# Tail scheduling in the expert phases: order of the last stores against the next segment's first loads, and a split gather and combine for the final batch

A Trainium2 kernel in raw Bass, reviewed for correctness before it was run.

## The reference

~~~python
import numpy as np
import jax
import jax.numpy as jnp
def _softmax(x, axis=-1):
    return jax.nn.softmax(x, axis=axis)
def _gelu(x):
    return jax.nn.gelu(x, approximate=True)
def _silu(x):
    return jax.nn.silu(x)
def _sigmoid(x):
    return jax.nn.sigmoid(x)
def _layernorm(x, axis=-1, eps=1e-05):
    m = jnp.mean(x, axis=axis, keepdims=True)
    v = jnp.var(x, axis=axis, keepdims=True)
    return (x - m) / jnp.sqrt(v + eps)
def _scatter_add(tgt, idx, src, axis=0):
    return tgt.at[idx].add(src)
def _segment_sum(src, seg, n):
    return jax.ops.segment_sum(src, seg, n)
kernel_name = 'mk_hybrid_d1_jaxref_r8_e7793c'
def setup_inputs(seed: int=0):
    np.random.seed(seed)
    _w = jnp.asarray
    def _L0_attn_a_setup():
        import jax, jax.numpy as jnp
        import numpy as np
        D_MODEL = 128
        D_QK = 128
        NUM_HEADS = 16
        HEAD_DIM = D_QK // NUM_HEADS
        V_DIM = D_MODEL // NUM_HEADS
        B, S = (2, 256)
        key = jax.random.key(seed)
        ks = jax.random.split(key, 9)
        sc = 0.02
        return {'x': jax.random.normal(ks[0], (B, S, D_MODEL), dtype=jnp.float32), 'Wqk': jax.random.normal(ks[1], (D_MODEL, 2 * D_QK), dtype=jnp.float32) * sc, 'bqk': jax.random.normal(ks[2], (2 * D_QK,), dtype=jnp.float32) * sc, 'Wv': jax.random.normal(ks[3], (D_MODEL, D_MODEL), dtype=jnp.float32) * sc, 'bv': jax.random.normal(ks[4], (D_MODEL,), dtype=jnp.float32) * sc, 'Wn': jax.random.normal(ks[5], (D_MODEL, NUM_HEADS), dtype=jnp.float32) * sc, 'bn': jax.random.normal(ks[6], (NUM_HEADS,), dtype=jnp.float32) * sc, 'Wo': jax.random.normal(ks[7], (D_MODEL, D_MODEL), dtype=jnp.float32) * sc, 'bo': jax.random.normal(ks[8], (D_MODEL,), dtype=jnp.float32) * sc}
    _L0_attn_a_in = _L0_attn_a_setup()
    def _L0_attn_b_setup():
        import jax, jax.numpy as jnp
        import numpy as np
        D_MODEL = 128
        N_HEADS = 16
        key = jax.random.key(seed)
        ks = jax.random.split(key, 9)
        B, L, D = (4, 256, D_MODEL)
        s = 1.0 / np.sqrt(D)
        return {'x': jax.random.normal(ks[0], (B, L, D), dtype=jnp.float32), 'wq': jax.random.normal(ks[1], (D, D), dtype=jnp.float32) * s, 'bq': jnp.zeros((D,), dtype=jnp.float32), 'wk': jax.random.normal(ks[2], (D, D), dtype=jnp.float32) * s, 'bk': jnp.zeros((D,), dtype=jnp.float32), 'wv': jax.random.normal(ks[3], (D, D), dtype=jnp.float32) * s, 'bv': jnp.zeros((D,), dtype=jnp.float32), 'wo': jax.random.normal(ks[4], (D, D), dtype=jnp.float32) * s, 'bo': jnp.zeros((D,), dtype=jnp.float32)}
    _L0_attn_b_in = _L0_attn_b_setup()
    def _L0_ffn_setup():
        import math
        import jax, jax.numpy as jnp
        from jax import lax
        import numpy as np
        E = 16
        K = 2
        CF = 1.25
        key = jax.random.key(seed)
        k0, k1, k2, k3, k4 = jax.random.split(key, 5)
        B, S, D, H = (2, 256, 128, 128)
        scale = 0.02
        return {'x': jax.random.normal(k0, (B, S, D), dtype=jnp.float32), 'router_w': jax.random.normal(k1, (D, E), dtype=jnp.float32) * scale, 'gate_w': jax.random.normal(k2, (E, D, H), dtype=jnp.float32) * scale, 'up_w': jax.random.normal(k3, (E, D, H), dtype=jnp.float32) * scale, 'down_w': jax.random.normal(k4, (E, H, D), dtype=jnp.float32) * scale}
    _L0_ffn_in = _L0_ffn_setup()
    _d = {'L0_attn_a_x': _L0_attn_a_in['x'], 'L0_attn_a_Wqk': _L0_attn_a_in['Wqk'], 'L0_attn_a_bqk': _L0_attn_a_in['bqk'], 'L0_attn_a_Wv': _L0_attn_a_in['Wv'], 'L0_attn_a_bv': _L0_attn_a_in['bv'], 'L0_attn_a_Wn': _L0_attn_a_in['Wn'], 'L0_attn_a_bn': _L0_attn_a_in['bn'], 'L0_attn_a_Wo': _L0_attn_a_in['Wo'], 'L0_attn_a_bo': _L0_attn_a_in['bo'], 'L0_attn_b_wq': _L0_attn_b_in['wq'], 'L0_attn_b_bq': _L0_attn_b_in['bq'], 'L0_attn_b_wk': _L0_attn_b_in['wk'], 'L0_attn_b_bk': _L0_attn_b_in['bk'], 'L0_attn_b_wv': _L0_attn_b_in['wv'], 'L0_attn_b_bv': _L0_attn_b_in['bv'], 'L0_attn_b_wo': _L0_attn_b_in['wo'], 'L0_attn_b_bo': _L0_attn_b_in['bo'], 'L0_ffn_router_w': _L0_ffn_in['router_w'], 'L0_ffn_gate_w': _L0_ffn_in['gate_w'], 'L0_ffn_up_w': _L0_ffn_in['up_w'], 'L0_ffn_down_w': _L0_ffn_in['down_w']}
    _x0 = _d['L0_attn_a_x']
    _d['L0_attn_a_x'] = jax.random.normal(jax.random.fold_in(jax.random.key(seed), 1), (16, 512, 128), dtype=_x0.dtype)
    del _x0
    return _d
def reference(L0_attn_a_x, L0_attn_a_Wqk, L0_attn_a_bqk, L0_attn_a_Wv, L0_attn_a_bv, L0_attn_a_Wn, L0_attn_a_bn, L0_attn_a_Wo, L0_attn_a_bo, L0_attn_b_wq, L0_attn_b_bq, L0_attn_b_wk, L0_attn_b_bk, L0_attn_b_wv, L0_attn_b_bv, L0_attn_b_wo, L0_attn_b_bo, L0_ffn_router_w, L0_ffn_gate_w, L0_ffn_up_w, L0_ffn_down_w):
    def _L0_attn_a_ref(x, Wqk, bqk, Wv, bv, Wn, bn, Wo, bo):
        import jax, jax.numpy as jnp
        import numpy as np
        D_MODEL = 128
        D_QK = 128
        NUM_HEADS = 16
        HEAD_DIM = D_QK // NUM_HEADS
        V_DIM = D_MODEL // NUM_HEADS
        B, S = (2, 256)
        b, s, _ = x.shape
        qk = x @ Wqk + bqk
        v = x @ Wv + bv
        n = x @ Wn + bn
        qk = qk.reshape(b, s, 2, NUM_HEADS, HEAD_DIM)
        q, k = (qk[:, :, 0], qk[:, :, 1])
        v = v.reshape(b, s, NUM_HEADS, V_DIM)
        scores = jnp.einsum('bthd,bshd->bhts', q, k)
        mask = jnp.tril(jnp.ones((s, s), dtype=scores.dtype))
        n_exp = jnp.exp(jnp.transpose(n, (0, 2, 1)))
        attn = scores * mask / n_exp[:, :, :, None]
        ctx = jnp.einsum('bhts,bshd->bthd', attn, v)
        ctx = ctx.reshape(b, s, D_MODEL)
        return ctx @ Wo + bo
    def _L0_attn_b_ref(x, wq, bq, wk, bk, wv, bv, wo, bo):
        import jax, jax.numpy as jnp
        import numpy as np
        D_MODEL = 128
        N_HEADS = 16
        B, L, D = x.shape
        H = N_HEADS
        d_k = D // H
        scale = 1.0 / np.sqrt(d_k).astype(np.float32)
        def proj(w, b):
            return (x @ w.T + b).reshape(B, L, H, d_k).transpose(0, 2, 1, 3)
        Q = proj(wq, bq)
        K = proj(wk, bk)
        V = proj(wv, bv)
        scores = jnp.einsum('bhqd,bhkd->bhqk', Q, K) * scale
        u = min(L, max(1, int(np.log(L))))
        top_u = jax.lax.top_k(scores.max(axis=-1), u)[1]
        q_sel = jnp.take_along_axis(Q, top_u[..., None], axis=2)
        attn = jax.nn.softmax(jnp.einsum('bhud,bhkd->bhuk', q_sel, K) * scale, axis=-1)
        ctx = jnp.einsum('bhuk,bhkd->bhud', attn, V)
        bi = jnp.arange(B)[:, None, None]
        hi = jnp.arange(H)[None, :, None]
        padded = jnp.zeros((B, H, L, d_k), dtype=x.dtype).at[bi, hi, top_u].set(ctx)
        out = padded.transpose(0, 2, 1, 3).reshape(B, L, D)
        return out @ wo.T + bo
    def _L0_ffn_ref(x, router_w, gate_w, up_w, down_w):
        import math
        import jax, jax.numpy as jnp
        from jax import lax
        import numpy as np
        E = 16
        K = 2
        CF = 1.25
        B, S, D = x.shape
        xf = x.reshape(-1, D)
        T = B * S
        capacity = max(1, math.ceil(T * K / E * CF))
        Cbuf = K * capacity
        logits = xf @ router_w
        probs = jax.nn.softmax(logits, axis=-1)
        w, idx = lax.top_k(probs, K)
        oh = jax.nn.one_hot(idx, E, dtype=w.dtype)
        rank = jnp.cumsum(oh, axis=0) - oh
        myrank = jnp.sum(rank * oh, axis=-1)
        keep = myrank < capacity
        w = jnp.where(keep, w, 0.0)
        flat_e = idx.reshape(-1)
        flat_w = w.reshape(-1)
        keep_f = keep.reshape(-1)
        tok = jnp.repeat(jnp.arange(T, dtype=jnp.int32), K)
        ohk = jax.nn.one_hot(flat_e, E, dtype=jnp.int32) * keep_f[:, None].astype(jnp.int32)
        pos = jnp.cumsum(ohk, axis=0) - ohk
        slot = jnp.sum(pos * ohk, axis=-1)
        e_idx = jnp.where(keep_f, flat_e, E)
        dispatch = jnp.full((E + 1, Cbuf), T, dtype=jnp.int32).at[e_idx, slot].set(tok)
        wbuf = jnp.zeros((E + 1, Cbuf), dtype=w.dtype).at[e_idx, slot].set(flat_w)
        dispatch = dispatch[:E]
        wbuf = wbuf[:E]
        x_pad = jnp.concatenate([xf, jnp.zeros((1, D), xf.dtype)], axis=0)
        xe = x_pad[dispatch]
        gate = jnp.einsum('ecd,edh->ech', xe, gate_w)
        up = jnp.einsum('ecd,edh->ech', xe, up_w)
        hidden = jax.nn.silu(gate) * up
        out = jnp.einsum('ech,ehd->ecd', hidden, down_w)
        out = out * wbuf[:, :, None]
        combined = jnp.zeros((T + 1, D), dtype=xf.dtype).at[dispatch.reshape(-1)].add(out.reshape(-1, D))
        return combined[:T].reshape(B, S, D)
    x = L0_attn_a_x
    x = x + _L0_attn_a_ref(_layernorm(x, axis=-1), L0_attn_a_Wqk, L0_attn_a_bqk, L0_attn_a_Wv, L0_attn_a_bv, L0_attn_a_Wn, L0_attn_a_bn, L0_attn_a_Wo, L0_attn_a_bo)
    x = x + _L0_ffn_ref(_layernorm(x, axis=-1), L0_ffn_router_w, L0_ffn_gate_w, L0_ffn_up_w, L0_ffn_down_w)
    x = x + _L0_attn_b_ref(_layernorm(x, axis=-1), L0_attn_b_wq, L0_attn_b_bq, L0_attn_b_wk, L0_attn_b_bk, L0_attn_b_wv, L0_attn_b_bv, L0_attn_b_wo, L0_attn_b_bo)
    x = x + _L0_ffn_ref(_layernorm(x, axis=-1), L0_ffn_router_w, L0_ffn_gate_w, L0_ffn_up_w, L0_ffn_down_w)
    return x
_drawn_inputs = setup_inputs
def setup_inputs(seed=0):
    import zlib
    import numpy as np
    out = dict(_drawn_inputs(seed))
    spreads = {'L0_attn_b_bq': (0.0, 0.609),
     'L0_attn_b_bk': (0.0, 0.601),
     'L0_attn_b_bv': (0.0, 0.743),
     'L0_attn_b_bo': (0.0, 0.1)}
    factors = {'L0_attn_a_bn': 8.0,
     'L0_attn_a_bo': 2.681,
     'L0_ffn_router_w': 8.0,
     'L0_ffn_gate_w': 8.0,
     'L0_ffn_up_w': 8.0,
     'L0_ffn_down_w': 8.0}
    for name, (base, spread) in spreads.items():
        noise = np.random.default_rng([zlib.crc32(name.encode()), seed]).standard_normal(out[name].shape)
        drawn = base * np.exp(spread * noise) if base else spread * noise
        out[name] = jnp.asarray(drawn.astype(out[name].dtype))
    for name, factor in factors.items():
        out[name] = (out[name] * factor).astype(out[name].dtype)
    return out
~~~

## The kernel before

This version passed the check below.

Parts that the change does not touch are left out, as marked.

~~~python
from contextlib import ExitStack
import concourse.bass as bass
from concourse import mybir
F32 = mybir.dt.float32
BF16 = mybir.dt.bfloat16
I32 = mybir.dt.int32
U32 = mybir.dt.uint32
ALU = mybir.AluOpType
ACT = mybir.ActivationFunctionType
AX = mybir.AxisListType
P = 128
D = 128
H = 16
DH = D // H
GH = 4
NG = H // GH
E = 16
K = 2
B = 16
SEQ = 512
TB = SEQ // P
T = B * SEQ
NT = T // P
CAP = -(-T * K * 5 // (E * 4))
UT = 2
UR = UT * P
SPAN = K * CAP + UR
GU = 2
GT = GU * UT
NX = 4
HALFB = B // 2
FIRST = (0, HALFB, 0, HALFB)
LAST = (HALFB, B, HALFB, B)
END = (HALFB, B, B + HALFB, 2 * B)
UNITS = -(-(HALFB * SEQ * K // UR + E - 1) // (GU * NX)) * GU * NX
GRP = UNITS // GU
DUMMY = E * SPAN
UNSENT = DUMMY + UR
ZROW = UNITS * UR
MID = B // 2
TOPU = 6
QG = P // NG
UA = TB * NG
RING = 3
PAIRS = TB * H // 2
HALF = SEQ // 2
LOWEST = -3.0e38
SLOTU = 8
EPS = 1e-5
SCALE = float(DH) ** -0.5
CALLS = B + 3
LNMAX = -(-K * CAP // UR)
NF = 3
def build(nc, w, out):
    ctx = ExitStack()
    with ctx:
        def sb(name, shape, dt=F32):
            return ctx.enter_context(nc.sbuf_tensor(name, shape, dt))
        def pb(name):
            return ctx.enter_context(nc.psum_tensor(name, [P, 512], F32))
        def sem(name):
            return ctx.enter_context(nc.semaphore(name))
        dispA = nc.dram_tensor("dispA", [DUMMY + UR, D], F32).ap()
        dispB = nc.dram_tensor("dispB", [DUMMY + UR, D], F32).ap()
        disp = (dispA, dispB)
        ybufA = nc.dram_tensor("ybufA", [ZROW + P, D], F32).ap()
        ybufB = nc.dram_tensor("ybufB", [ZROW + P, D], F32).ap()
# ... lines 68 to 182 left out
        qTs = [sb(f"qT{h}", [P, SEQ]) for h in range(2)]
        kTs = [sb(f"kT{h}", [P, SEQ + HALF]) for h in range(2)]
        xnb = [xna, *(sb(f"xnb{r}", [P, TB, D]) for r in range(1, 4))]
        xsel = sb("xsel", [P, P])
        xctx = sb("xctx", [P, P])
        voutb = sb("voutb", [P, D])
        vbias = sb("vbias", [P, P])
        pT = [sb(f"pT{n}", [P, GH, P]) for n in range(2 * NG)]
        selT, sel, aexp, aexpT = pT[0], *(t[:, :, :].rearrange("p a b -> p (a b)") for t in pT[1:4])
        rel = [t[:, :, :].rearrange("p (q a) b -> p q (a b)", q=2) for t in pT[4:4 + RING]]
        toks = [sb(f"tok{h}", [P, TB, 2 * D]) for h in range(2)]
        VSTEP = D + DH
        stm = [sb(f"stm{c}", [P, D]) for c in range(TB - 1)]
        ctxT = sb("ctxT", [P, SEQ])
        smax = [sb(f"smax{h}", [P, TB, H]) for h in range(2)]
        mT = sb("mT", [H, SEQ])
        m8 = sb("m8", [H, SLOTU])
        m8i = sb("m8i", [H, SLOTU], U32)
        m8f = sb("m8f", [H, SLOTU])
        idg = sb("idg", [H, H, SLOTU])
        idc = sb("idc", [P, 1])
        qsel = sb("qsel", [P, P])
        amax = sb("amax", [P, 1])
        aneg = sb("aneg", [P, 1])
        asum = sb("asum", [P, 1])
        ainv = sb("ainv", [P, 1])
        cxm = sb("cxm", [P, P])
        cwo = sb("cwo", [P, D])
        pair = [ctx.enter_context(nc.psum_tensor(f"pair{i}", [P, 2, 512], F32)) for i in range(RING)]
        bank = [pb(f"bank{i}") for i in range(2)] + [pair[i // 2][:, i % 2, :] for i in range(2 * RING)]
        names = ("w_in w_in2 vm_zero consts1 consts2 consts3 headof_done qbias_done ms0 ms1 wnr x_in0 x_in1 bias_added " + " ".join(f"{k}_{n}" for k in ("att", "ffn") for n in "xn_ready tp_done xT_ready".split()) + " stats moments rs rstd_ready "
                 ""
                 "x1_ready logits_done lmax_done lsub_done lexp_done lsum_done linv_done top_done topi_done topf_done oneh_done "
                 "rank_done rkoh_done rk_done ohnew_done ohsum_done keep_done sbase_done soff_done sval_done sgo_done slots_ready "
                 "w_ready sent0 sent1 counts_done tb table_done tables zeroed stored_all "
                 "xe_in0 xe_in1 xe_tp xeT_ready unit_w_ready gu_done silu_done hid_done y_done y_ready xe_in2 xe_in3 y_out0 y_out1 "
                 "slg_ready got0 got1 comb0 combined "
                 "n_done q_done k_done kv_done einv_ready qT_ready turns_ready kT_ready lefts past_done stats2 unit_w_act tok_ready vm_ready pv_done sc_done pT_ready state_done stm_ready ctxT_ready o_done "
                 "bproj_done qm_ready bkT_ready selrow_done xsel_done att_scaled ffn_scaled xselq_ready xctx_done xctx_ready bsc_done relu_done bmax_done kdiff_done vbias_done vout_done voutb_done mT_done mTs_done m8_done m8i_done m8f_done idg_done "
                 "idx_done idc_done sel_done qsel_done qsel_ready att_done amax_done aneg_done aexp_done aeT_done aeT_ready cx_done cx_ready "
                 "cw_done ainv_done cw_ready bo_done x_out settled fetched")
        s = {n: sem(n) for n in names.split()}
        block = ctx.enter_context(nc.Block())
        def tiles_of(b):
            return bass.ds(b * TB, TB)
        x_b = w["x"].rearrange("b (t p) d -> b p t d", p=P)
        out_b = out.rearrange("b (t p) d -> b p t d", p=P)
        WLOADS = 20
        def settle(eng):
            eng.sem_inc(s["settled"], 1)
        AHEAD = 16
        def each_batch(eng, body):
            body(0, 0, 0, last=False)
            with eng.Fori(0, B // 2 - 2) as i:
                body(2 * i + 1, i, 1)
                body(2 * i + 2, i + 1, 0)
            body(B - 3, B // 2 - 2, 1)
            body(B - 2, B // 2 - 1, 0, fetch=False)
            body(B - 1, B // 2 - 1, 1, next=False, fetch=False)
        def each_batch_b(eng, body):
            body(0, 0, 0, last=False, before=False)
            body(1, 0, 1, before=False)
            for i in range(B // 2 - 2):
                body(2 * i + 2, i + 1, 0)
                body(2 * i + 3, i + 1, 1)
            body(B - 2, B // 2 - 1, 0, fetch=False)
            body(B - 1, B // 2 - 1, 1, next=False, fetch=False)
        def each_four(eng, body):
            body(0, 0, 0, 0, last=False, before=False)
            body(1, 0, 1, 1, before=False)
            for i in range(B // 4 - 1):
                for k in range(4):
                    body(4 * i + 2 + k, 2 * i + 1 + k // 2, k % 2, (2 + k) % 4)
# ... lines 256 to 278 left out
        def _(sp):
# ... lines 280 to 294 left out
            def x_ahead(i, h):
                sp.wait_ge(s[f"x_in{h}"], (i + 1) * 16)
                sp.dma_start(xs[:, tiles_of(2 * i + 2 + h), :], x_b[2 * i + 2 + h]).then_inc(s[f"x_in{h}"], 16)
            for h in range(2):
                x_ahead(0, h)
            for dst, src in ((f_w[:, :, 0:D], w["f_gate"].rearrange("e d h -> d e h")),
                             (f_w[:, :, D:2 * D], w["f_up"].rearrange("e d h -> d e h")),
                             (f_w[:, :, 2 * D:3 * D], w["f_down"].rearrange("e d h -> d e h")),
                             (b_wq[:, :], w["b_wqT"]), (b_wk[:, :], w["b_wkT"]),
                             (b_wv[:, :], w["b_wvT"]), (b_wo[:, :], w["b_woT"]),
                             (cols[:, 3:4], w["b_bq"].rearrange("(p a) -> p a", a=1)),
                             (cols[:, 4:5], w["b_bk"].rearrange("(p a) -> p a", a=1)),
                             (cols[:, 6:7], w["b_bv"].rearrange("(p a) -> p a", a=1)),
                             (b_bo[:, :], w["b_bo"].rearrange("(a n) -> a n", a=1).to_broadcast([P, D]))):
                sp.dma_start(dst, src).then_inc(s["w_in2"], 16)
            with sp.Fori(1, B // 2 - 1) as i:
                for h in range(2):
                    x_ahead(i, h)
            sp.wait_ge(s["consts1"], 1)
            for area in disp:
                sp.dma_start(area[DUMMY:DUMMY + UR, :].rearrange("(p a) d -> p (a d)", a=UT), zeros[:, :]).then_inc(s["zeroed"], 16)
            for y in ybuf:
                sp.dma_start(y[ZROW:ZROW + P, :], zeros[:, 0:D]).then_inc(s["zeroed"], 16)
            for e in range(E):
                sp.wait_ge(s["sc_done"], e // 2 * UA + e % 2 * (UA // 2) + 1)
                sp.dma_start(dispB[e * SPAN:(e + 1) * SPAN, :].rearrange("(p a x) d -> p a (x d)", p=P, x=UT),
                             zeros[:, :].unsqueeze(1).to_broadcast([P, SPAN // UR, UT * D])).then_inc(s["zeroed"], 16)
            def load(seg, g):
                r = g % NX
                if g >= NX:
                    sp.wait_ge(s["xe_tp"], seg * GRP + g - NX + 1)
                rows = nc.values_load_multi_w_load_instructions(
                    table[seg % 2][0:1, g * GU:g * GU + GU], engines=[mybir.EngineType.SP], min_val=0, max_val=DUMMY)[1]
                for u in range(GU):
                    sp.dma_start(xe[seg % 2][r][:, UT * u:UT * (u + 1), :], disp[seg % 2][bass.ds(rows[u], UR), :].rearrange(
                        "(p a) d -> p a d", a=UT)).then_inc(s[f"xe_in{r}"], 16)
            def begin(seg):
                if seg % 2 == 0:
                    sp.wait_ge(s["zeroed"], 16 * (4 + E + E * (seg // 2)))
                    clear_tails(sp, seg, range(E))
                sp.wait_ge(s["tables"], 2 * (seg + 1))
                sp.wait_ge(s["zeroed"], 16 * (4 + E + E * (seg // 2 + 1)))
                for h in range(2):
                    sp.wait_ge(s[f"sent{h}"], 16 * TB * K * END[seg] // 2)
                if seg < 2:
                    sp.wait_ge(s["sc_done"], UA * (B - 1 + seg))
                else:
                    sp.wait_ge(s["bsc_done"], 2 * PAIRS * (B - 1 + seg % 2))
                for r in range(NX):
                    load(seg, r)
            def experts(seg):
                def store(g):
                    sp.wait_ge(s["y_ready"], g + 2 + seg * GRP)
                    at = g * GU * UR
                    sp.dma_start(ybuf[seg % 2][at:at + GU * UR, :].rearrange("(u p a) d -> p u (a d)", p=P, a=UT),
                                 ye[g % 2][:, :, :].rearrange("p (u a) d -> p u (a d)", a=UT)).then_inc(s[f"y_out{g % 2}"], 16)
                for g in range(GRP):
                    if g + NX < GRP:
                        load(seg, g + NX)
                    if g >= 2:
                        store(g - 2)
                if seg % 2 == 0:
                    begin(seg + 1)
                for g in (GRP - 2, GRP - 1):
                    store(g)
            begin(0)
            experts(0)
            experts(1)
            begin(2)
            experts(2)
            experts(3)
            for i in range(B):
                sp.wait_ge(s["combined"], i + 1 + B)
                sp.dma_start(out_b[i], xs[:, tiles_of(i), :]).then_inc(s["x_out"], 16)
            sp.wait_ge(s["x_out"], 16 * B)
        @block.gpsimd
        def _(pool):
            pool.memset(ident[:, :], 0.0)
            pool.memset(ones[:, :], 1.0)
            pool.memset(onesb[:, :], 1.0)
            pool.memset(zeros[:, :], 0.0).then_inc(s["consts1"], 1)
            pool.memset(block8[:, :], 1.0)
            pool.memset(causal[:, :], 1.0)
            pool.memset(before[:, :], 1.0)
            pool.memset(headrow[:, :, :], 0.0)
            pool.memset(headpos[:, :, :], 0.0)
            pool.memset(ohsum[:, :], 0.0)
            pool.memset(vmyg[:, :], 0.0).then_inc(s["vm_zero"], 1)
            pool.memset(m8f[:, :], -1.0)
            pool.memset(mhalf[:, :], -0.5)
            for k in range(K):
                pool.memset(ksign[:, :, k], 2.0 * k - 1.0)
                pool.memset(kbase[:, :, k], float(CAP - 1 + k - UNSENT)).then_inc(s["ms0"], 1)
            pool.wait_ge(s["ms0"], K)
            pool.affine_select(out=ident[:, :], in_=ident[:, :], compare_op=ALU.not_equal, fill=1.0, base=0,
                               pattern=[[-1, P]], channel_multiplier=1)
            pool.affine_select(out=causal[:, :], in_=causal[:, :], compare_op=ALU.is_ge, fill=0.0, base=0,
                               pattern=[[1, P]], channel_multiplier=-1)
            pool.affine_select(out=before[:, :], in_=before[:, :], compare_op=ALU.is_ge, fill=0.0, base=-1,
                               pattern=[[1, P]], channel_multiplier=-1)
            pool.affine_select(out=headrow[:, :, :], in_=headrow[:, :, :], compare_op=ALU.not_equal, fill=1.0, base=0,
# ... lines 396 to 412 left out
            iota(ebase[:, :], CAP, [[SPAN, E]], 0).then_inc(s["consts2"], 1)
            def send(g, i, h, tiles=range(TB)):
                if 0 in tiles:
                    pool.wait_ge(s["slots_ready"], g + 1)
                area = disp[second(g)]
                if g == HALFB and 0 in tiles:
                    pool.wait_ge(s["zeroed"], 16 * (4 + E))
                for j in tiles:
                    for k in range(K):
                        pool.indirect_dma_start(
# ... lines 423 to 425 left out
            def places(b, g, h):
                cols = slice(b * TB * K, (b + 1) * TB * K)
                pool.wait_ge(s["rk_done"], g + 2)
                if g >= 2:
                    pool.wait_ge(s[f"sent{h}"], 16 * TB * K * (g // 2))
                if second(g):
                    pool.wait_ge(s["lefts"], 2 * nth_second(g) + 2)
                    pool.tensor_tensor(past_cap[:, :, :], rank[:, :, :], left[:, :, :], ALU.subtract).then_inc(s["past_done"], 1)
                    pool.wait_ge(s["past_done"], nth_second(g) + 1)
                    pool.tensor_scalar(keep[:, :, :], past_cap[:, :, :], 0.0, None, ALU.is_lt)
                else:
                    pool.tensor_scalar(keep[:, :, :], rank[:, :, :], float(CAP), None, ALU.is_lt)
                pool.tensor_tensor(soff[:, :, :], rank[:, :, :], ksign[:, :, :], ALU.mult).then_inc(s["soff_done"], 1)
                pool.wait_ge(s["sbase_done"], g + 1)
                pool.wait_ge(s["soff_done"], g + 1)
                pool.tensor_tensor(sgo[:, :, :], sbase[:, :, :], soff[:, :, :], ALU.add).then_inc(s["sgo_done"], 1)
                pool.tensor_tensor(wts[:, cols].rearrange("p (t k) -> p t k", k=K), topw[:, :, :], keep[:, :, :], ALU.mult)
                pool.wait_ge(s["sgo_done"], g + 1)
                pool.tensor_tensor(sval[:, :, :], sgo[:, :, :], keep[:, :, :], ALU.mult).then_inc(s["sval_done"], 1)
                pool.tensor_copy(expt[:, cols].rearrange("p (t k) -> p t k", k=K), topf[:, :, :])
                pool.wait_ge(s["sval_done"], g + 1)
                pool.tensor_scalar(sli[h][:, :].rearrange("p (t k) -> p t k", k=K), sval[:, :, :], float(UNSENT), None,
                                   ALU.add).then_inc(s["slots_ready"], 1)
                pool.tensor_scalar(sent_at[:, cols].rearrange("p (t k) -> p t k", k=K), sval[:, :, :], float(UNSENT), None,
                                   ALU.add).then_inc(s["w_ready"], 1)
            def norm_scale(call, W):
                pool.wait_ge(s["moments"], call + 1)
                if call < CALLS:
                    pool.wait_ge(s["att_xn_ready"], min(call, B))
                    pool.wait_ge(s["ffn_xn_ready"], max(call - 3, 0))
                else:
                    pool.wait_ge(s["ffn_xn_ready"], B)
                pool.tensor_scalar(lnv[:, 0:W], mv[:, 0:W, 1], EPS, None, ALU.add).then_inc(s["rs"], 1)
                pool.tensor_scalar(negm[:, 0:W], mv[:, 0:W, 0], -1.0, None, ALU.mult)
                pool.wait_ge(s["rs"], 2 * call + 1)
                pool.tensor_tensor(rstd[:, 0:W], lnv[:, 0:W], mhalf[:, 0:W], ALU.pow).then_inc(s["rs"], 1)
                pool.wait_ge(s["rs"], 2 * call + 2)
                pool.tensor_tensor(nmr[:, 0:W], negm[:, 0:W], rstd[:, 0:W], ALU.mult).then_inc(s["rstd_ready"], 1)
            def fetch(g, h, rows=range(TB * K)):
                if 0 in rows:
                    pool.wait_ge(s["slg_ready"], g + 1)
                    settle(pool)
                for j in rows:
                    pool.indirect_dma_start(
                        out=yg[h][:, j, :], out_offset=None, in_=ybuf[second(g)],
                        in_offset=bass.IndirectOffsetOnAxis(ap=slg[h][:, j:j + 1], axis=0),
                    ).then_inc(s[f"got{h}"], 16)
            def add_bias(b, g, row):
                pool.wait_ge(s["att_xn_ready"], g + 1)
                xb = xs[:, tiles_of(b), :]
                pool.tensor_tensor(xb, xb, row[:, :].unsqueeze(1).to_broadcast([P, TB, D]), ALU.add).then_inc(s["bias_added"], 1)
            pool.wait_ge(s["w_in"], 16 * 13)
            def copies(seg, g):
                at = seg * GRP + g
                if g == 0:
                    pool.wait_ge(s["tables"], 2 * (seg + 1))
                    pool.wait_ge(s["w_in2"], 16 * 11)
                if at >= NX:
                    pool.wait_ge(s["y_done"], at - NX + 1)
                ex = weights_of(mybir.EngineType.Pool, seg, g, 1)
                for u in range(GU):
                    last = pool.tensor_copy(unit_w[g % NX][:, u, :], f_w[:, bass.ds(ex[u], 1), :].rearrange("p a n -> p (a n)"))
                last.then_inc(s["unit_w_ready"], 1)
            def masked_v(b, h, c, first=False):
                pool.wait_ge(s["tok_ready"], 2 * b + 2)
                if not first:
                    pool.wait_ge(s["pv_done"], (b - 1) * UA + GH * (c + 1))
                dst = vm[:, c, :].rearrange("p (j x) -> p j x", x=VSTEP)[:, :, 0:D].rearrange(
                    "p j (g y) -> p j g y", y=GH * DH)[:, :, :, 0:DH]
                src = toks[h][:, c, D:2 * D].rearrange("p (g j d) -> p j g d", g=NG, j=GH)
                pool.tensor_copy(dst, src).then_inc(s["vm_ready"], 1)
            def attention_a(b, u, h, last=True, next=True, fetch=True, before=True):
                if last:
                    for c in range(TB):
                        masked_v(b, h, c)
                if not next:
                    for g in range(NX):
                        copies(0, g)
                def send_rest(j, n):
                    if b >= 4:
                        pool.wait_ge(s["pT_ready"], b * UA + n)
                        send(b - 4, (b - 4) // 2, h, (j,))
                send_rest(1, 1)
# ... lines 509 to 523 left out
            each_batch_b(pool, attention_a)
            def send_beside(g, i, h, group, tiles=range(TB)):
                for n, j in enumerate(tiles):
                    pool.wait_ge(s["xe_tp"], group + n)
                    send(g, i, h, (j,))
# ... lines 529 to 537 left out
            def stored(seg):
                for h in range(2):
                    pool.wait_ge(s[f"y_out{h}"], AHEAD + 16 * (seg + 1) * GRP // 2)
            for g in range(NX):
                copies(1, g)
# ... lines 543 to 594 left out
                if fetch_:
                    norm_scale(att_call(b + 2), TB)
                    normed(b + 2, b + 2 + B, xnb[(x + 2) % 4], "att", 0, att_call(b + 2))
                send_tile(26, 2)
                add_bias(b, b + B, b_bo)
                send_tile(29, 3)
            norm_scale(CALLS, TB)
            normed(0, B, xnb[0], "att", 0, CALLS)
            norm_scale(CALLS + 1, TB)
            normed(1, B + 1, xnb[1], "att", 0, CALLS + 1)
            key_differences(0, 0)
            each_four(pool, lambda b, u, h, x, last=True, next=True, fetch=True, before=True: body(b, u, h, x, last, next, fetch, before))
            def send_beside(g, i, h, group, tiles=range(TB)):
                for n, j in enumerate(tiles):
                    pool.wait_ge(s["xe_tp"], 2 * GRP + group + n)
                    send(g, i, h, (j,))
            norm_scale(ffn_call(B - 2), TB)
            normed(B - 2, 2 * B - 2, xnf[(2 * B - 2) % NF], "ffn", 0, ffn_call(B - 2))
            places(B - 3, 2 * B - 3, 1)
            selected_rows(B - 1)
            send_beside(2 * B - 3, B - 2, 1, 3)
            places(B - 2, 2 * B - 2, 0)
            send_beside(2 * B - 2, B - 1, 0, 9, (0, 1))
            norm_scale(ffn_call(B - 1), TB)
            normed(B - 1, 2 * B - 1, xnf[(2 * B - 1) % NF], "ffn", 0, ffn_call(B - 1))
            send_beside(2 * B - 2, B - 1, 0, 13, (2, 3))
            places(B - 1, 2 * B - 1, 1)
            send_beside(2 * B - 1, B - 1, 1, 17)
            for g in range(NX):
                copies(3, g)
            stored(2)
            fetch(B, 0)
            fetch(B + 1, 1)
            for b in range(2, B):
                if b == HALFB:
                    stored(3)
                fetch(B + b, b % 2)
        @block.scalar
        def _(act):
            act.wait_ge(s["w_in"], 16 * 13)
            act.activation(a_wnr[:, :].rearrange("p (h d) -> p h d", h=H),
                           a_wn[:, :].unsqueeze(2).to_broadcast([P, H, DH]), ACT.Copy).then_inc(s["wnr"], 1)
            act.activation(cols[:, 2:3], cols[:, 5:6], ACT.Copy, scale=-1.0).then_inc(s["wnr"], 1)
            act.wait_ge(s["wnr"], 2)
            def turned(n, kind, dst, src=bank[0]):
                act.wait_ge(s[kind + "_tp_done"], n + 1)
                act.activation(dst[:, :], src[:, :], ACT.Copy).then_inc(s[kind + "_xT_ready"], 1)
            def apply_norm(b, n, dst, kind, q, call):
                act.wait_ge(s["rstd_ready"], call + 1)
                if kind == "ffn" and n >= NF:
                    act.wait_ge(s[f"sent{(n - NF) % 2}"], 16 * TB * K * ((n - NF) // 2 + 1))
                for j in range(TB):
                    at = q * TB + j
                    last = act.activation(dst[:, j, :], xs[:, b * TB + j, :], ACT.Identity, bias=nmr[:, at:at + 1],
                                          scale=rstd[:, at:at + 1])
                last.then_inc(s[kind + "_xn_ready"], 1)
            def route_exp(g):
                act.wait_ge(s["lsub_done"], g + 1)
                act.activation(lexp[:, :, :], lsub[:, :, :], ACT.Exp).then_inc(s["lexp_done"], 1)
            act.wait_ge(s["consts3"], 1)
            def log_scale(b):
                act.wait_ge(s["n_done"], b + 1)
                act.activation(einv[:, :], bank[3][:, :], ACT.Exp, bias=cols[:, 2:3], scale=-1.0).then_inc(s["einv_ready"], 1)
            def keys_turns(b, h):
                act.wait_ge(s["k_done"], b + 1)
                act.activation(kTs[h][:, 0:SEQ], bank[3][:, :], ACT.Identity, bias=cols[:, 1:2]).then_inc(s["kT_ready"], 1)
                act.wait_ge(s["qT_ready"], b + 1)
                for j in range(GH):
                    last = act.activation(apart[h][:, j, :], qTs[h][:, :], ACT.Copy, scale=inturn[:, j:j + 1])
                last.then_inc(s["turns_ready"], 1)
            def context_a(b):
                act.wait_ge(s["pv_done"], b * UA + UA)
                act.activation(ctxT[:, :], bank[1][:, :], ACT.Copy).then_inc(s["ctxT_ready"], 1)
# ... lines 668 to 693 left out
            def experts(seg, pieces=None):
                base, G = seg * GRP, GRP
                def xT(g):
                    act.wait_ge(s["xe_tp"], g + 1 + base)
# ... lines 698 to 817 left out
        def _(dve):
# ... lines 819 to 826 left out
            dve.wait_ge(s["w_in"], 16 * 13)
            def batch_stats(q, b, tiles=range(TB)):
                for j in tiles:
                    last = dve.bn_stats(st[:, q * TB + j, :], xs[:, b * TB + j, :])
                return last
# ... lines 832 to 933 left out
            def attention_a(b, u, h, last=True, next=True, fetch=True, before=True):
                call = b + 2
                W = TB * (int(last) + int(fetch))
# ... lines 937 to 995 left out
            def table_counts(seg, at):
                new = at[:, 0:K * E].rearrange("p (k e) -> p k e", k=K)
                dve.wait_ge(s["counts_done"], seg + 1)
                if seg % 2:
                    link(dve.tensor_tensor(cnt[:, :, :], new, capleft[:, :, :], ALU.min))
                else:
                    link(dve.tensor_scalar(cnt[:, :, :], new, float(CAP), None, ALU.min))
                dve.memset(ohsum[:, :], 0.0)
# ... lines 1004 to 1062 left out
            def experts(seg, pieces=None):
                base, G = seg * GRP, GRP
                def hidden(g):
                    h = g % 2
# ... lines 1067 to 1081 left out
            def indices(b, h):
                dve.tensor_copy(slg[h][:, :], slots[:, bass.ds(b * TB * K, TB * K)]).then_inc(s["slg_ready"], 1)
            def add_choice(b, h, k, done, tiles=range(TB)):
                for j in tiles:
                    xb = xs[:, b * TB + j, :]
                    last = dve.scalar_tensor_tensor(out=xb, in0=yg[h][:, K * j + k, :],
                                                    scalar=wts[:, bass.ds((b * TB + j) * K + k, 1)], in1=xb,
                                                    op0=ALU.mult, op1=ALU.add)
                if TB - 1 in tiles:
                    last.then_inc(done, 1)
            def add_first(b, h, tiles=range(TB)):
                if 0 in tiles:
                    dve.wait_ge(s[f"got{h}"], (b // 2 + 1) * 16 * TB * K)
                add_choice(b, h, 0, s["comb0"], tiles)
            def add_second(b, h, tiles=range(TB)):
                if 0 in tiles:
                    dve.wait_ge(s["comb0"], b + 1)
                add_choice(b, h, 1, s["combined"], tiles)
            def chain_a(g):
                b = B - 1
# ... lines 1102 to 1142 left out
            def start_b(g):
# ... lines 1144 to 1147 left out
                if g == 7:
                    dve.wait_ge(s["combined"], 1)
                    norm(CALLS, 0)
                if g == 12:
                    dve.wait_ge(s["voutb_done"], 1)
                    dve.wait_ge(s["combined"], 2)
                    norm(CALLS + 1, 1)
            experts(0, chain_a)
# ... lines 1156 to 1208 left out
            def body(b, u, h, x, last=True, next=True, fetch=True, before=True):
                for n in range(PAIRS):
# ... lines 1211 to 1248 left out
                    if fetch and n == 22:
                        dve.wait_ge(s["combined"], b + 3)
                        dve.wait_ge(s["moments"], att_call(b + 2))
                        batch_stats(0, b + 2, (0, 1))
# ... lines 1253 to 1301 left out
                if 11 <= g < 14:
                    table_slots(2, (g - 11,))
                if g == 14:
                    route_max(b + B, bank[0])
                if g == 15:
                    route_top(b + B)
                if g == 16:
                    route_ranks(b + B, bank[0])
                if g == 17:
                    table_counts(3, bank[0])
                if g == 18:
                    table_starts(3)
                    table_rows(3)
                if g == 19:
                    table_copy(3, bank[0])
                if g == 20:
                    indices(0, 0)
                    indices(1, 1)
            def add_all(b, parts=range(2)):
                h = b % 2
                if 0 in parts:
                    dve.wait_ge(s[f"got{h}"], ((B + b) // 2 + 1) * 16 * TB * K)
                    add_choice(b, h, 0, s["comb0"], range(TB))
                if 1 in parts:
                    dve.wait_ge(s["comb0"], b + B + 1)
                    add_choice(b, h, 1, s["combined"], range(TB))
                    if b + 2 < B:
                        indices(b + 2, h)
            EARLY = (GRP - 4) // 3
            def second_pieces(g):
                if g < 3:
                    table_slots(3, (g,))
                if g >= 5 and (g - 5) % 3 < 2 and (g - 5) // 3 < EARLY:
                    add_all((g - 5) // 3, ((g - 5) % 3,))
            experts(2, pieces)
            experts(3, second_pieces)
            for b in range(EARLY, B):
                add_all(b)
        @block.tensor
        def _(pe):
            def turn(n, kind, src, dst=bank[0]):
                pe.wait_ge(s[kind + "_xn_ready"], n + 1)
                for j in range(TB):
                    last = pe.transpose(dst[:, j * P:(j + 1) * P], src[:, j, :], ident[:, :])
                last.then_inc(s[kind + "_tp_done"], 1)
            def logits(g, lg):
                pe.wait_ge(s["ffn_xT_ready"], g + 1)
                for j in range(TB):
                    last = pe.matmul(lg[:, j * E:(j + 1) * E], xfT[:, j * P:(j + 1) * P], rt_w[:, :], start=True, stop=True)
                last.then_inc(s["logits_done"], 1)
            def ranks(g, lg):
                pe.wait_ge(s["oneh_done"], g + 1)
                KE = K * E
                rk = lg[:, P:2 * P]
                pe.matmul(rk.rearrange("p (t n) -> p t n", n=KE), onesb[:, :],
                          ohsum[:, :].unsqueeze(1).to_broadcast([P, TB, KE]), start=True, stop=False)
                for j in range(TB - 1):
                    pe.matmul(lg[:, P + (j + 1) * KE:2 * P].rearrange("p (t n) -> p t n", n=KE), onesb[:, :],
                              oneh[:, j, :, :].rearrange("p k e -> p (k e)").unsqueeze(1).to_broadcast([P, TB - 1 - j, KE]),
                              start=False, stop=False)
                pe.matmul(rk, before[:, :], oneh[:, :, :, :].rearrange("p t k e -> p (t k e)"), start=False,
                          stop=True).then_inc(s["rank_done"], 1)
            pe.wait_ge(s["consts3"], 1)
            pe.wait_ge(s["wnr"], 1)
            pe.wait_ge(s["w_in"], 16 * 13)
            def project_n(b):
                pe.wait_ge(s["att_xT_ready"], b + 1)
                pe.matmul(bank[3][:, :], a_wnr[:, :], xnT[:, :], start=True, stop=True).then_inc(s["n_done"], 1)
            def project_q(b):
                pe.matmul(bank[0][:, :], a_wq[:, :], xnT[:, :], start=True, stop=True).then_inc(s["q_done"], 1)
            def project_k(b):
                pe.wait_ge(s["einv_ready"], b + 1)
                pe.matmul(bank[3][:, :], a_wk[:, :], xnT[:, :], start=True, stop=True).then_inc(s["k_done"], 1)
            def project_kv(b, half):
                if half:
                    pe.wait_ge(s["tok_ready"], 2 * b + 1)
                else:
                    pe.wait_ge(s["kT_ready"], b + 1)
                for j in range(2):
# ... lines 1381 to 1391 left out
            def state(b, h, c):
                if c:
                    pe.wait_ge(s["stm_ready"], b * (TB - 1) + c)
                else:
                    pe.wait_ge(s["tok_ready"], 2 * b + 2)
                pe.matmul(bank[2][:, 0:D], toks[h][:, c, 0:D], toks[h][:, c, D:2 * D], start=(c == 0), stop=True,
# ... lines 1398 to 1418 left out
            def attention_a(b, u, h, last=True, next=True, fetch=True, before=True):
# ... lines 1420 to 1465 left out
                if next:
                    project_kv(b + 1, 1)
                else:
                    pe.wait_ge(s["x1_ready"], b)
                    turn(b - 1, "ffn", xnf[(b - 1) % NF])
# ... lines 1471 to 1488 left out
            def experts(seg, pieces=None):
                base, G = seg * GRP, GRP
                if seg == 0:
                    pe.wait_ge(s["w_in2"], 16 * 11)
# ... lines 1493 to 1499 left out
                def gate_up(g):
# ... lines 1501 to 1503 left out
                    if g >= NX:
                        pe.wait_ge(s["unit_w_act"], seg * (GRP - NX) + g - NX + 1)
                    for k in range(2):
                        for u in range(GU):
# ... lines 1508 to 1610 left out
            def body(b, u, h, x, last=True, next=True, fetch=True, before=True):
                pe.wait_ge(s["bkT_ready"], b + 1)
                pe.wait_ge(s["kdiff_done"], b + 1)
                for n in range(PAIRS):
# ... lines 1615 to 1646 left out
                    if before and n == 23:
                        if next:
                            pe.wait_ge(s["bkT_ready"], b + 2)
                        else:
                            pe.wait_ge(s["mTs_done"], b)
                        turn(b - 2 + B, "ffn", xnf[(b - 2 + B) % NF])
# ... lines 1653 to 1660 left out
                    if b in (MID + 2, MID + 3) and n == 30:
                        pe.wait_ge(s["lsub_done"], b + B - 1)
                        if b == MID + 2:
                            counts(2, bank[0])
                        else:
                            table_rows(2, bank[0])
                    if last and n == 31:
# ... lines 1668 to 1678 left out
            experts(1, start_b)
            pe.wait_ge(s["y_ready"], 2 * GRP + 1)
            each_four(pe, body)
            def pieces(g):
# ... lines 1683 to 1729 left out
_NAMES = {"x": "L0_attn_a_x", "a_Wv": "L0_attn_a_Wv", "a_bv": "L0_attn_a_bv",
# ... lines 1731 to 1734 left out
_TURNED = {"b_wqT": "L0_attn_b_wq", "b_wkT": "L0_attn_b_wk", "b_wvT": "L0_attn_b_wv", "b_woT": "L0_attn_b_wo"}
def kernel(**inputs):
# ... lines 1737 to 1744 left out
    w = {n: nc.dram_tensor("in_" + n, a.shape, mybir.dt.from_np(a.dtype), kind="ExternalInput").ap() for n, a in arrays.items()}
    out = nc.dram_tensor("out", (B, SEQ, D), F32, kind="ExternalOutput").ap()
# ... lines 1747 to 1750 left out
~~~

## The change

The change shortens two tails. On SP, the waits that open the next expert segment move into `ready`, and that segment's first four loads are interleaved with the last three stores of the current segment, so its first two loads can go out sooner. For the last batch, the gather of the final token tile signals its own semaphore `got_end`. VectorE can then add both expert choices for the first three tiles while that last gather is still in flight, and finish the remaining tile afterwards.

~~~diff
--- before.py
+++ after.py
@@ -215,9 +215,9 @@
                  "x1_ready logits_done lmax_done lsub_done lexp_done lsum_done linv_done top_done topi_done topf_done oneh_done "
                  "rank_done rkoh_done rk_done ohnew_done ohsum_done keep_done sbase_done soff_done sval_done sgo_done slots_ready "
                  "w_ready sent0 sent1 counts_done tb table_done tables zeroed stored_all "
                  "xe_in0 xe_in1 xe_tp xeT_ready unit_w_ready gu_done silu_done hid_done y_done y_ready xe_in2 xe_in3 y_out0 y_out1 "
-                 "slg_ready got0 got1 comb0 combined "
+                 "slg_ready got0 got1 got_end comb0 combined "
                  "n_done q_done k_done kv_done einv_ready qT_ready turns_ready kT_ready lefts past_done stats2 unit_w_act tok_ready vm_ready pv_done sc_done pT_ready state_done stm_ready ctxT_ready o_done "
                  "bproj_done qm_ready bkT_ready selrow_done xsel_done att_scaled ffn_scaled xselq_ready xctx_done xctx_ready bsc_done relu_done bmax_done kdiff_done vbias_done vout_done voutb_done mT_done mTs_done m8_done m8i_done m8f_done idg_done "
                  "idx_done idc_done sel_done qsel_done qsel_ready att_done amax_done aneg_done aexp_done aeT_done aeT_ready cx_done cx_ready "
                  "cw_done ainv_done cw_ready bo_done x_out settled fetched")
@@ -327,9 +327,9 @@
                     table[seg % 2][0:1, g * GU:g * GU + GU], engines=[mybir.EngineType.SP], min_val=0, max_val=DUMMY)[1]
                 for u in range(GU):
                     sp.dma_start(xe[seg % 2][r][:, UT * u:UT * (u + 1), :], disp[seg % 2][bass.ds(rows[u], UR), :].rearrange(
                         "(p a) d -> p a d", a=UT)).then_inc(s[f"xe_in{r}"], 16)
-            def begin(seg):
+            def ready(seg):
                 if seg % 2 == 0:
                     sp.wait_ge(s["zeroed"], 16 * (4 + E + E * (seg // 2)))
                     clear_tails(sp, seg, range(E))
                 sp.wait_ge(s["tables"], 2 * (seg + 1))
@@ -339,25 +339,34 @@
                 if seg < 2:
                     sp.wait_ge(s["sc_done"], UA * (B - 1 + seg))
                 else:
                     sp.wait_ge(s["bsc_done"], 2 * PAIRS * (B - 1 + seg % 2))
+            def begin(seg):
+                ready(seg)
                 for r in range(NX):
                     load(seg, r)
             def experts(seg):
                 def store(g):
                     sp.wait_ge(s["y_ready"], g + 2 + seg * GRP)
                     at = g * GU * UR
                     sp.dma_start(ybuf[seg % 2][at:at + GU * UR, :].rearrange("(u p a) d -> p u (a d)", p=P, a=UT),
                                  ye[g % 2][:, :, :].rearrange("p (u a) d -> p u (a d)", a=UT)).then_inc(s[f"y_out{g % 2}"], 16)
-                for g in range(GRP):
+                for g in range(GRP - 1):
                     if g + NX < GRP:
                         load(seg, g + NX)
                     if g >= 2:
                         store(g - 2)
                 if seg % 2 == 0:
-                    begin(seg + 1)
-                for g in (GRP - 2, GRP - 1):
-                    store(g)
+                    ready(seg + 1)
+                    load(seg + 1, 0)
+                    load(seg + 1, 1)
+                store(GRP - 3)
+                if seg % 2 == 0:
+                    load(seg + 1, 2)
+                store(GRP - 2)
+                if seg % 2 == 0:
+                    load(seg + 1, 3)
+                store(GRP - 1)
             begin(0)
             experts(0)
             experts(1)
             begin(2)
@@ -460,17 +469,17 @@
                 pool.wait_ge(s["rs"], 2 * call + 1)
                 pool.tensor_tensor(rstd[:, 0:W], lnv[:, 0:W], mhalf[:, 0:W], ALU.pow).then_inc(s["rs"], 1)
                 pool.wait_ge(s["rs"], 2 * call + 2)
                 pool.tensor_tensor(nmr[:, 0:W], negm[:, 0:W], rstd[:, 0:W], ALU.mult).then_inc(s["rstd_ready"], 1)
-            def fetch(g, h, rows=range(TB * K)):
+            def fetch(g, h, rows=range(TB * K), end=()):
                 if 0 in rows:
                     pool.wait_ge(s["slg_ready"], g + 1)
                     settle(pool)
                 for j in rows:
                     pool.indirect_dma_start(
                         out=yg[h][:, j, :], out_offset=None, in_=ybuf[second(g)],
                         in_offset=bass.IndirectOffsetOnAxis(ap=slg[h][:, j:j + 1], axis=0),
-                    ).then_inc(s[f"got{h}"], 16)
+                    ).then_inc(s["got_end" if j in end else f"got{h}"], 16)
             def add_bias(b, g, row):
                 pool.wait_ge(s["att_xn_ready"], g + 1)
                 xb = xs[:, tiles_of(b), :]
                 pool.tensor_tensor(xb, xb, row[:, :].unsqueeze(1).to_broadcast([P, TB, D]), ALU.add).then_inc(s["bias_added"], 1)
@@ -627,9 +636,9 @@
             fetch(B + 1, 1)
             for b in range(2, B):
                 if b == HALFB:
                     stored(3)
-                fetch(B + b, b % 2)
+                fetch(B + b, b % 2, end=range(K * (TB - 1), K * TB) if b == B - 1 else ())
         @block.scalar
         def _(act):
             act.wait_ge(s["w_in"], 16 * 13)
             act.activation(a_wnr[:, :].rearrange("p (h d) -> p h d", h=H),
@@ -1334,10 +1343,19 @@
                 if g >= 5 and (g - 5) % 3 < 2 and (g - 5) // 3 < EARLY:
                     add_all((g - 5) // 3, ((g - 5) % 3,))
             experts(2, pieces)
             experts(3, second_pieces)
-            for b in range(EARLY, B):
+            for b in range(EARLY, B - 1):
                 add_all(b)
+            def add_tiles(b, tiles):
+                add_choice(b, b % 2, 0, s["comb0"], tiles)
+                if TB - 1 in tiles:
+                    dve.wait_ge(s["comb0"], b + B + 1)
+                add_choice(b, b % 2, 1, s["combined"], tiles)
+            dve.wait_ge(s["got1"], B * 16 * TB * K - 16 * K)
+            add_tiles(B - 1, range(TB - 1))
+            dve.wait_ge(s["got_end"], 16 * K)
+            add_tiles(B - 1, (TB - 1,))
         @block.tensor
         def _(pe):
             def turn(n, kind, src, dst=bank[0]):
                 pe.wait_ge(s[kind + "_xn_ready"], n + 1)
~~~

## The check

The check is the build for the chip, then a run in the instruction-level simulator with its race detector on. The run must end, and the outputs must be finite and agree with the reference within bounds. The ways it can end:

A. it passes
B. a data race: two accesses to the same memory (SBUF, PSUM or DRAM) that nothing orders, a PSUM bank conflict among them
C. a semaphore race: a wait that different increments can meet, or an increment or clear that is not ordered with a wait and can change what the wait sees
D. deadlock or hang: instructions wait on each other for ever, whether the build finds the cycle, the simulator stops, or the run times out
E. NaN or inf turns up in an output or on the way
F. wrong values: finite, but they differ from the reference by more than the check allows
G. a read of memory that was never written or still holds another tile's data, or an access out of bounds
H. the build refuses the kernel: no space, an operand or instruction that the hardware rules do not allow, or a check of the builder such as low-precision accumulation
I. the chip stops the program with an error

## The review, before the run

**SP loop.** GRP is 24 and NX is 4. The shortened loop `for g in range(GRP - 1)` still issues loads 4..23 (g up to 19) and stores 0..20. Stores 21, 22 and 23 follow, so every store is issued once and in the old order. The y_out0/y_out1 totals are unchanged.

**xe buffers.** Loads for seg+1 write `xe[(seg+1) % 2]`, the other parity from the running segment. That parity's earlier readers are covered by the sc_done or bsc_done wait kept in `ready`. Safe.

**xe_in semaphores.** These are shared across segments, so a new load must not satisfy a wait meant for group 20..23.
- Loads 0 and 1 follow the y_ready wait of store 20, load 2 follows store 21, and load 3 follows store 22.
- This needs PE to have taken in group g+1 before the output of group g is ready.
- The old code issued all four loads after store 21, which needed a lead of two groups, and it passed. The new order asks for less.

**Deadlock at `ready(seg + 1)`.** It now stands before store 21 instead of after it.
- Reuse of ye for group 23 needs store 21, so the tables must not depend on that group.
- In segment 2 the visible `pieces` finish `table_copy(3, bank[0])` at g == 19, and the last sends wait for xe_tp of at most 2*GRP+20. Both come early enough.
- The body of `chain_a` is not shown. A similar placement makes a cycle unlikely.

**Gather counts.** got1 receives 16 odd batches × 8 rows × 16 = 2048, less two rows × 16 for the final tile, which is 2016. The wait `B * 16 * TB * K - 16 * K` is 2048 − 32 = 2016. Rows 6 and 7 go to got_end, which reaches 32 = 16*K. `K * j + k` with j = 3 gives rows 6 and 7. The preceding odd batch waits for 1920. All match.

**comb0 and combined counts.** `add_choice` increments only when TB-1 is in tiles, so the three-tile call adds nothing and the one-tile call adds one to each. The final values are 32 and 32, so SP's last `combined` wait is met and covers the earlier tiles.

**The doubtful place: `add_tiles(B - 1, range(TB - 1))`.**
- The first `add_choice` writes `xs[:, b * TB + j, :]` for j = 0, 1, 2 through `out=xb`.
- The second `add_choice` reads the same three slices as `in1=xb` and writes them again.
- The only wait between them is under `if TB - 1 in tiles:`, which is false for this call. No DVE instruction in this stretch increments any semaphore either. Nothing but queue order separates a write of xs from the read and rewrite three instructions later.

`add_all` always waited on `comb0` between the two choices, although the accesses to one tile were at least four instructions apart. `add_second` does the same. Elsewhere DVE waits on its own `combined` before `batch_stats`, Pool waits on its own `sgo_done`, and ACT waits on its own `wnr`. The kernel consistently treats program order as insufficient.

The Trainium skill's VectorE page says the drain between VectorE instructions does not make a same-engine read-after-write safe. It also reports that one intervening operation removed the stale read in its measurement, so the values might come out right on silicon. A race detector needs an ordering edge, and tiles 0..2 have none. Tile 3 has its `comb0` wait and is fine.

A repair would put an increment on the last first-choice instruction of the three-tile piece and wait for it before the second choice.

**Numerics.** Each tile gets the same two additions in the same order, with the same wts and yg indices. No shape or dtype changes.

Least trust: the missing wait between the two choices on tiles 0..2.

Chances: A 13%, B 76%, C 4%, D 4%, E 0.5%, F 1.5%, G 0.5%, H 0.5%, I 0%.

Forecast: B

## The result

The version failed with a data race.

~~~text
RaceCondition: Single-core race (core 0)
READ(xs) without proper synchronization with prior op WRITE(xs) which is DVE instruction #4439, but this READ is only synchronized with DVE instructions through #4434.
Prior Instruction I-19906 : DVE TensorScalarPtr wait:S[got1]>=2016 out=[dt.float32@xs_set+7680:[[8192, 128], [1, 128]]] in=[dt.float32@vmyg_set+1024:[[2176, 128], [1, 128]], dt.float32@wts_set+120:[[128, 128], [1, 1]], dt.float32@xs_set+7680:[[8192, 128], [1, 128]]] op0=AluOpType.mult reverse0=False op1=AluOpType.add reverse1=False apply_transpose=False is_tensor_scalar_addr=False is_scalar_tensor_tensor=True is_tensor_tensor_scan=False negate_second_output=False 
Current Instruction I-19909 : DVE TensorScalarPtr out=[dt.float32@xs_set+7680:[[8192, 128], [1, 128]]] in=[dt.float32@vmyg_set+1152:[[2176, 128], [1, 128]], dt.float32@wts_set+121:[[128, 128], [1, 1]], dt.float32@xs_set+7680:[[8192, 128], [1, 128]]] op0=AluOpType.mult reverse0=False op1=AluOpType.add reverse1=False apply_transpose=False is_tensor_scalar_addr=False is_scalar_tensor_tensor=True is_tensor_tensor_scan=False negate_second_output=False 
~~~

## The repair

A later version passed the same check. Against the failing version:

~~~diff
--- before.py
+++ after.py
@@ -210,19 +210,19 @@
         cwo = sb("cwo", [P, D])
         pair = [ctx.enter_context(nc.psum_tensor(f"pair{i}", [P, 2, 512], F32)) for i in range(RING)]
         bank = [pb(f"bank{i}") for i in range(2)] + [pair[i // 2][:, i % 2, :] for i in range(2 * RING)]
         names = ("w_in w_in2 vm_zero consts1 consts2 consts3 headof_done qbias_done ms0 ms1 wnr x_in0 x_in1 bias_added " + " ".join(f"{k}_{n}" for k in ("att", "ffn") for n in "xn_ready tp_done xT_ready".split()) + " stats moments rs rstd_ready "
                  ""
                  "x1_ready logits_done lmax_done lsub_done lexp_done lsum_done linv_done top_done topi_done topf_done oneh_done "
                  "rank_done rkoh_done rk_done ohnew_done ohsum_done keep_done sbase_done soff_done sval_done sgo_done slots_ready "
                  "w_ready sent0 sent1 counts_done tb table_done tables zeroed stored_all "
                  "xe_in0 xe_in1 xe_tp xeT_ready unit_w_ready gu_done silu_done hid_done y_done y_ready xe_in2 xe_in3 y_out0 y_out1 "
-                 "slg_ready got0 got1 got_end comb0 combined "
+                 "slg_ready got0 got1 got_end comb_head combined_head comb0 combined "
                  "n_done q_done k_done kv_done einv_ready qT_ready turns_ready kT_ready lefts past_done stats2 unit_w_act tok_ready vm_ready pv_done sc_done pT_ready state_done stm_ready ctxT_ready o_done "
                  "bproj_done qm_ready bkT_ready selrow_done xsel_done att_scaled ffn_scaled xselq_ready xctx_done xctx_ready bsc_done relu_done bmax_done kdiff_done vbias_done vout_done voutb_done mT_done mTs_done m8_done m8i_done m8f_done idg_done "
                  "idx_done idc_done sel_done qsel_done qsel_ready att_done amax_done aneg_done aexp_done aeT_done aeT_ready cx_done cx_ready "
                  "cw_done ainv_done cw_ready bo_done x_out settled fetched")
         s = {n: sem(n) for n in names.split()}
         block = ctx.enter_context(nc.Block())
         def tiles_of(b):
             return bass.ds(b * TB, TB)
         x_b = w["x"].rearrange("b (t p) d -> b p t d", p=P)
@@ -366,22 +366,26 @@
                 if seg % 2 == 0:
                     load(seg + 1, 3)
                 store(GRP - 1)
             begin(0)
             experts(0)
             experts(1)
             begin(2)
             experts(2)
             experts(3)
-            for i in range(B):
+            for i in range(B - 1):
                 sp.wait_ge(s["combined"], i + 1 + B)
                 sp.dma_start(out_b[i], xs[:, tiles_of(i), :]).then_inc(s["x_out"], 16)
-            sp.wait_ge(s["x_out"], 16 * B)
+            sp.wait_ge(s["combined_head"], 1)
+            sp.dma_start(out_b[B - 1][:, 0:TB - 1, :], xs[:, NT - TB:NT - 1, :]).then_inc(s["x_out"], 16)
+            sp.wait_ge(s["combined"], 2 * B)
+            sp.dma_start(out_b[B - 1][:, TB - 1:TB, :], xs[:, NT - 1:NT, :]).then_inc(s["x_out"], 16)
+            sp.wait_ge(s["x_out"], 16 * (B + 1))
         @block.gpsimd
         def _(pool):
             pool.memset(ident[:, :], 0.0)
             pool.memset(ones[:, :], 1.0)
             pool.memset(onesb[:, :], 1.0)
             pool.memset(zeros[:, :], 0.0).then_inc(s["consts1"], 1)
             pool.memset(block8[:, :], 1.0)
             pool.memset(causal[:, :], 1.0)
             pool.memset(before[:, :], 1.0)
@@ -1340,27 +1344,33 @@
             def second_pieces(g):
                 if g < 3:
                     table_slots(3, (g,))
                 if g >= 5 and (g - 5) % 3 < 2 and (g - 5) // 3 < EARLY:
                     add_all((g - 5) // 3, ((g - 5) % 3,))
             experts(2, pieces)
             experts(3, second_pieces)
             for b in range(EARLY, B - 1):
                 add_all(b)
-            def add_tiles(b, tiles):
-                add_choice(b, b % 2, 0, s["comb0"], tiles)
-                if TB - 1 in tiles:
-                    dve.wait_ge(s["comb0"], b + B + 1)
-                add_choice(b, b % 2, 1, s["combined"], tiles)
+            def add_tiles(b, k, tiles):
+                for j in tiles:
+                    xb = xs[:, b * TB + j, :]
+                    last = dve.scalar_tensor_tensor(out=xb, in0=yg[b % 2][:, K * j + k, :],
+                                                    scalar=wts[:, bass.ds((b * TB + j) * K + k, 1)], in1=xb,
+                                                    op0=ALU.mult, op1=ALU.add)
+                return last
             dve.wait_ge(s["got1"], B * 16 * TB * K - 16 * K)
-            add_tiles(B - 1, range(TB - 1))
+            add_tiles(B - 1, 0, range(TB - 1)).then_inc(s["comb_head"], 1)
+            dve.wait_ge(s["comb_head"], 1)
+            add_tiles(B - 1, 1, range(TB - 1)).then_inc(s["combined_head"], 1)
             dve.wait_ge(s["got_end"], 16 * K)
-            add_tiles(B - 1, (TB - 1,))
+            add_tiles(B - 1, 0, (TB - 1,)).then_inc(s["comb0"], 1)
+            dve.wait_ge(s["comb0"], 2 * B)
+            add_tiles(B - 1, 1, (TB - 1,)).then_inc(s["combined"], 1)
         @block.tensor
         def _(pe):
             def turn(n, kind, src, dst=bank[0]):
                 pe.wait_ge(s[kind + "_xn_ready"], n + 1)
                 for j in range(TB):
                     last = pe.transpose(dst[:, j * P:(j + 1) * P], src[:, j, :], ident[:, :])
                 last.then_inc(s[kind + "_tp_done"], 1)
             def logits(g, lg):
                 pe.wait_ge(s["ffn_xT_ready"], g + 1)
~~~

## Which parts matter

Each of these was run through the same check:

- only the part of the repair at lines 219 to 219 (from `"slg_ready got0 got1 got_end comb0 combined "`) of the failing version: failed with a data race, as before
- the repair without its part at lines 375 to 378 (from `for i in range(B):`) of the failing version: passed the check
- the repair without its part at lines 1349 to 1357 (from `def add_tiles(b, tiles):`) of the failing version: failed with a data race, as before

## Why

**The fault.** It lies in the new helper and its first call:

`def add_tiles(b, tiles):`
`if TB - 1 in tiles:`
`dve.wait_ge(s["comb0"], b + B + 1)`
`add_tiles(B - 1, range(TB - 1))`

With tiles 0, 1 and 2, TB - 1 = 3 is not among them, so the helper skips its wait. `add_choice` guards its increment with the same test, so neither pass increments anything. The first pass writes `xs` for tiles 0 to 2. The second pass then reads those tiles as `in1=xb` and writes them again, on the same engine, with no semaphore between the passes.

**The message, counted out.**
- A partition of `xs` holds 8192 floats, 64 tiles of 128. Offset 7680 is tile 60, which is (B - 1) * TB + 0, so j = 0 of batch 15.
- The `wts` offsets 120 and 121 are 60 * K + 0 and 60 * K + 1, so the prior instruction is choice 0 and the current one is choice 1. The other inputs differ by 128, which is one gathered row of `yg[1]`.
- The prior instruction carries `wait:S[got1]>=2016`, the wait just before the three-tile call. I-19906 to I-19908 are choice 0 on j = 0, 1, 2, and I-19909 opens choice 1.
- The tool says the read is ordered only through DVE #4434, while the write is #4439. Counting back, #4435 to #4438 fit the four second-choice additions of batch 14, and #4434 fits the last of its first-choice additions. That is the instruction whose `comb0` increment `add_all(14)` waits for. This mapping is an inference from the count, but it fits exactly. DVE waits on nothing of its own between that wait and the reported read.

The tool reports j = 0. By the code, j = 1 and j = 2 have the same gap, but no printed message shows them. Tile 3 is different: its call contains TB - 1, so it increments `comb0` and waits for it.

**What removes it.** The part at lines 1349 to 1357 decides. Without it the repair still fails with a data race, and with everything except the SP part the check passes. Inside that part the working lines are

`add_tiles(B - 1, 0, range(TB - 1)).then_inc(s["comb_head"], 1)`
`dve.wait_ge(s["comb_head"], 1)`

The increment sits on the last of the three choice 0 additions, and DVE waits for it before choice 1 starts. This is a cure: it is a real wait on completion, and no access is hidden from the checker. The separate increment and wait for tile 3 restate what the failing version already had.

**What supports it or has nothing to do with it.** The change at line 219 alone still races. It only creates the semaphores, and by reading, `s["comb_head"]` needs that name. The SP part at lines 375 to 378, which stores the first three tiles of the last batch early, is not needed for the check, since the repair without it passes. In that run nothing in the printed code waits for `combined_head`.

The reordered expert loads and stores on SP and the `got_end` split stay unchanged in both repaired versions that passed, so they are not the cause.

**Not settled.** A still smaller repair, with only `comb_head` added to the old helper for the three-tile call, was not run.

## On a chip

Harm on a chip is possible in principle but not shown. The Trainium skill's VectorE page says the drain between operations does not make a same-engine read-after-write safe, yet in its measurement one intervening operation removed the stale read, and here two stand between the write and the read of each tile. No run shown was made on a chip.

## The review in hindsight

The forecast was right, and so was the place. The deciding step was to evaluate `if TB - 1 in tiles:` for the argument `range(TB - 1)`: the wait is skipped, and the increment inside `add_choice` is skipped with it. The review then said that "Nothing but queue order separates a write of xs from the read and rewrite three instructions later", and the tool named exactly that pair, I-19906 and I-19909.

It also weighed the skill page's intervening-operation result correctly: that may spare the values on silicon but gives the race detector no ordering edge. The repair it proposed, an increment on the last first-choice instruction and a wait before the second choice, is what the decisive part does. Its clearance of the SP reordering and the `got1`/`got_end` counts is consistent with the passing repair, which keeps both. No real flaw stands out.

## What to carry to other kernels

When a loop is split into pieces, evaluate every "last element" condition for each piece: a guarded increment or wait that always fired for the whole range may fire for only one of the pieces. Two VectorE passes over the same buffer, the second reading what the first wrote, need a completion wait or an explicit drain between them in each piece; here the check did not accept queue order, even with two other instructions in between. The counts other engines wait for can still come out right while such an inner edge is missing, so check the inner edges separately from the totals.
